# A change to a kernel

A Trainium2 kernel in raw Bass. Each change is traced through the code before it is run; then its result is given, and at the end why.

## The inputs

The reference program's inputs, by name, type and shape:

~~~text
L0_attn_x: float32 [1, 2048, 128]
L0_attn_Wqkv: float32 [128, 384]
L0_attn_bqkv: float32 [384]
L0_attn_Wout: float32 [128, 128]
L0_attn_bout: float32 [128]
L0_ffn_W_up: float32 [64, 1024]
L0_ffn_A_up: float32 [64, 64, 32]
L0_ffn_B_up: float32 [64, 64, 32]
L0_ffn_scale_up: float32 [1]
L0_ffn_bias_up: float32 [4096]
L0_ffn_W_down: float32 [64, 4096]
L0_ffn_A_down: float32 [64, 32, 64]
L0_ffn_B_down: float32 [64, 32, 64]
L0_ffn_scale_down: float32 [1]
L0_ffn_bias_down: float32 [1024]
L1_attn_W_in: float32 [512, 128]
L1_attn_conv_w: float32 [256, 1, 4]
L1_attn_conv_b: float32 [256]
L1_attn_W_B: float32 [64, 256]
L1_attn_W_C: float32 [256, 64]
L1_attn_D_param: float32 [256]
L1_attn_W_out: float32 [128, 256]
L1_attn_ln_gamma: float32 [128]
L1_attn_ln_beta: float32 [128]
L1_ffn_phi_w: float32 [2048, 128]
L1_ffn_phi_b: float32 [2048]
L1_ffn_expert_w: float32 [64, 128, 128]
L1_ffn_expert_b: float32 [64, 128]
~~~

## The kernel

This version passes the check below. Parts that the changes do not touch are left out, as marked.

~~~python
from contextlib import ExitStack
import numpy as np
import concourse.bass as bass
from concourse import mybir
F32 = mybir.dt.float32
BF16 = mybir.dt.bfloat16
I32 = mybir.dt.int32
U32 = mybir.dt.uint32
ALU = mybir.AluOpType
ACT = mybir.ActivationFunctionType
AX_X = mybir.AxisListType.X
P = 128
# ... lines 13 to 32 left out
            self.cleared.append(self.nc.alloc_semaphore(name=f"{self.tag}_{name}"))
            return self.cleared[-1]
        return self.ctx.enter_context(self.nc.semaphore(f"{self.tag}_{name}"))
class Norm:
    def __init__(self, nc, a, name, nt, in_psum=False):
        self.nc, self.nt = nc, nt
        self.dve_tiles = range(0, nt // 2) if in_psum else range(0, nt, 2)
        self.act_tiles = range(nt // 2, nt) if in_psum else range(1, nt, 2)
        self.stats = a.sb(f"{name}_stats", [P, nt, 6])
        self.tmp = a.sb(f"{name}_tmp", [P, 8, nt])
        self.chain = Count(a.sem(f"{name}_chain"))
        self.var_ready = a.sem(f"{name}_var")
        self.std_ready = a.sem(f"{name}_std")
        self.factors = a.sem(f"{name}_factors")
        self.by_dve = a.sem(f"{name}_by_dve")
        self.by_act = a.sem(f"{name}_by_act")
    def tile_stats(self, t, src):
        self.chain.up(self.nc.vector.bn_stats(self.stats[:, t, :], src))
    def variance(self, dve, t0=0, t1=None):
        t1 = self.nt if t1 is None else t1
        v, tmp, st = self.nc.vector, self.tmp, self.stats
        col = lambda k: tmp[:, k, t0:t1]
        self.chain.settle(dve)
        me, mo, se, so = (st[:, t0:t1, k] for k in (1, 4, 2, 5))
        v.tensor_tensor(col(0), me, mo, ALU.add)
        v.tensor_tensor(col(1), me, mo, ALU.subtract)
        self.chain.up(v.tensor_tensor(col(3), se, so, ALU.add))
        self.chain.settle(dve)
        v.tensor_scalar(col(2), col(0), 0.5, None, ALU.mult)
        self.chain.up(v.scalar_tensor_tensor(out=col(4), in0=col(1), scalar=0.25, in1=col(1), op0=ALU.mult, op1=ALU.mult))
        self.chain.up(v.tensor_scalar(col(3), col(3), 1.0 / P, EPS, ALU.mult, ALU.add))
        self.chain.settle(dve)
        v.tensor_tensor(col(5), col(3), col(4), ALU.add).then_inc(self.var_ready, 1)
    def invert(self, dve, t0=0, t1=None, mark=0):
        t1 = self.nt if t1 is None else t1
        v = self.nc.vector
        col = lambda k: self.tmp[:, k, t0:t1]
        dve.wait_ge(self.std_ready, mark + 1)
        self.chain.up(v.reciprocal(col(6), col(7)))
        self.chain.settle(dve)
        v.scalar_tensor_tensor(out=col(1), in0=col(2), scalar=-1.0, in1=col(6), op0=ALU.mult, op1=ALU.mult).then_inc(self.factors, 1)
    def finish(self, dve, t0=0, t1=None, mark=0):
        self.variance(dve, t0, t1)
        self.invert(dve, t0, t1, mark)
    def root(self, act, t0=0, t1=None, mark=0):
        t1 = self.nt if t1 is None else t1
        act.wait_ge(self.var_ready, mark + 1)
        self.nc.scalar.activation(self.tmp[:, 7, t0:t1], self.tmp[:, 5, t0:t1], ACT.Sqrt).then_inc(self.std_ready, 1)
    def scale(self, t, dst, src):
        return self.nc.vector.tensor_scalar(dst, src, self.tmp[:, 2, t:t + 1], self.tmp[:, 6, t:t + 1],
                                            ALU.subtract, ALU.mult)
def scale_on_dve(ln, dst, src):
    for t in ln.dve_tiles:
        ln.scale(t, dst(t), src(t)).then_inc(ln.by_dve, 1)
def scale_on_act(act, ln, dst, src):
    act.wait_ge(ln.factors, 1)
    for t in ln.act_tiles:
        ln.nc.scalar.activation(dst(t), src(t), ACT.Identity, bias=ln.tmp[:, 1, t:t + 1], scale=ln.tmp[:, 6, t:t + 1]).then_inc(ln.by_act, 1)
def tiles_scaled(eng, ln, n):
    eng.wait_ge(ln.by_dve, n // 2)
    eng.wait_ge(ln.by_act, n // 2)
def add_dve_tiles(dve, ln, x, y, done=None):
    for n, t in enumerate(ln.dve_tiles):
        dve.wait_ge(ln.by_dve, n + 1)
        ins = ln.nc.vector.tensor_tensor(x[:, t, :], x[:, t, :], y(t), ALU.add)
        if done is not None:
            ins.then_inc(done, 1)
def add_act_tiles(pool, ln, x, y, done=None):
    for n, t in enumerate(ln.act_tiles):
        pool.wait_ge(ln.by_act, n + 1)
        ins = ln.nc.gpsimd.tensor_tensor(x[:, t, :], x[:, t, :], y(t), ALU.add)
        if done is not None:
            ins.then_inc(done, 1)
def attention(nc, x, c, d):
    H, DH, T = 16, 8, 2048
    NT = T // P
    NG, GH, NP = 4, 4, 8
    NW = NT + 1
    NU = 8
    FLAG, PARTS = 48, 49
# ... lines 113 to 119 stand in the diff
    with ExitStack() as ctx:
        used = []
        a = Alloc(nc, ctx, "at", used)
        psum = a.ps("psum", [P, 8, 512])
        SN, ST, PV, MISC = 0, 3, 6, 7
        qs = a.sb("q_stack", [P, NP, NW * P], BF16)
        ks = a.sb("k_stack", [P, NP, (NT + 2) * P], BF16)
        v9 = a.sb("v_and_one", [P, NT + 2, H, DH + 1])
        a_t = a.sb("attn_t", [P, NW * P])
        wqkv = a.sb("wqkv", [P, 3 * P])
        bqk = a.sb("bqk", [P, 2])
        bv = a.sb("bv", [P, 1])
        wout = a.sb("wout", [P, P])
        bout = a.sb("bout", [1, P])
        bias = a.sb("bias_row", [1, P])
        bias_parts = a.sb("bias_parts", [1, 3, P], BF16)
        bias_rows = a.sb("bias_rows", [3, P], BF16)
        xn = a.sb("xn", [P, NT, P])
        y = xn
        xt = a.sb("xt", [P, T])
        rest = a.sb("rest", [P, 2, 2, 512])
        part = {k: a.sb(f"part_{k}", [P, 2, T], BF16) for k in "hml"}
        ones = a.sb("ones", [3, (NT + 2) * P], BF16)
        flags = a.sb("flags", [1, (NT + 2) * P], BF16)
        mask = a.sb("mask", [P, 2 * P], BF16)
        spare = a.sb("spare", [P, 1])
        masked = a.sb("masked", [P, len(ON_DVE), 2, 2 * P], BF16)
        nm = a.sb("neg_max", [P, 2, 2, 3, NP])
        m_t = a.sb("neg_max_t", [3 * H, 2, P], BF16)
        e = a.sb("exp", [P, NG, GH, 2, P])
        rec = a.sb("rec", [P, H])
        attn = a.sb("attn", [P, H, DH])
        o_sb = a.sb("values_t", [P, NG, P])
        ln, ln_y = Norm(nc, a, "ln_x", NT), Norm(nc, a, "ln_y", NT)
        x_loaded = [a.sem(f"x_loaded_{k}") for k in range(len(GROUPS))]
        ident_loaded, qk_loaded, out_loaded = a.sem("ident_loaded"), a.sem("qk_loaded"), a.sem("out_loaded")
        pads, ones_filled, flags_filled, rows_in, v9_filled = (a.sem(k) for k in ("pads", "ones_filled", "flags_filled", "rows_in", "v9_filled"))
        consts, pv_zeroed = a.sem("consts"), a.sem("pv_zeroed")
        tp_done, xt_ready, q_done, k_done, v_done, hi_ready, rest_ready, mid_ready, low_ready, v_ready = (a.sem(k) for k in (
            "tp_psum", "xt_ready", "q_psum", "k_psum", "v_psum", "hi_ready", "rest_ready", "mid_ready", "low_ready", "v_ready"))
        stacked = [a.sem(f"stacked_{k}") for k in range(len(STACKS))]
        bias_done, bias_ready, bias_in = a.sem("bias_psum"), a.sem("bias_ready"), a.sem("bias_in")
        sn_done, sn_free, nch, mt_done, mt_ready = (a.sem(k) for k in ("sn_psum", "sn_free", "neg_max_chain", "mt_psum", "mt_ready"))
        proj_done = a.sem("proj_psum")
        nm_in = [a.sem(f"nm_in_{k}") for k in range(2)]
        st_done, exp_done, sel_done, pv_done, o_ready, on_done, rec_ready, norm_done, at_done, at_ready, y_ready = (a.sem(k) for k in (
            "st_psum", "exp_done", "sel_done", "pv_psum", "values_sbuf", "values_psum", "rec_ready", "norm_done", "at_psum", "at_ready", "y_ready"))
        misc_bf = psum[0:3 * H, MISC, 0:64].bitcast(BF16)
        head = lambda m, i: (m % 2, 2 * (m // 2) + i)
        other = lambda m: m ^ 1
        def nat_unit(w, m):
            return NU * w + m
        with nc.Block() as block:
            @block.sync
            def _(sp):
                rows = d["x"].rearrange("(t p) c -> p t c", p=P)
                sp.dma_start(x[:, 0:4, :], rows[:, 0:4, :]).then_inc(x_loaded[0], 16)
                sp.dma_start(c["ident"][:, :], d["ident"]).then_inc(ident_loaded, 16)
                sp.dma_start(wqkv[:, :], d["wqkv"]).then_inc(qk_loaded, 16)
                sp.dma_start(bqk[:, :], d["bqk"]).then_inc(qk_loaded, 16)
                for k in (1, 2):
                    t0, t1 = GROUPS[k]
                    sp.dma_start(x[:, t0:t1, :], rows[:, t0:t1, :]).then_inc(x_loaded[k], 16)
                sp.dma_start(bv[:, :], d["bv"]).then_inc(out_loaded, 16)
                sp.dma_start(wout[:, :], d["wout"]).then_inc(out_loaded, 16)
                sp.dma_start(bout[:, :], d["bout"].rearrange("(a n) -> a n", a=1)).then_inc(out_loaded, 16)
                sp.wait_ge(ones_filled, 1)
                sp.wait_ge(pads, 1)
                sp.wait_ge(flags_filled, 1)
                for half in range(2):
                    p0 = 64 * half
                    sp.dma_start(ks[p0 + FLAG:p0 + FLAG + 1, :, :], flags[:, :].unsqueeze(1).broadcast_to([1, NP, (NT + 2) * P])).then_inc(rows_in, 16)
                    sp.dma_start(ks[p0 + PARTS:p0 + PARTS + 3, :, :], ones[:, :].unsqueeze(1).broadcast_to([3, NP, (NT + 2) * P])).then_inc(rows_in, 16)
                    sp.dma_start(qs[p0 + FLAG:p0 + FLAG + 1, :, :], ones[0:1, 0:NW * P].unsqueeze(1).broadcast_to([1, NP, NW * P])).then_inc(rows_in, 16)
                def stack(group, kind):
                    r0, r1 = STACKS[group]
                    sp.wait_ge({"h": hi_ready, "m": mid_ready, "l": low_ready}[kind], 2 * r1 // 512)
                    for which, (dst, terms, pad) in enumerate(((qs, TERMS_Q, 64), (ks, TERMS_K, P))):
                        for n, k in enumerate(terms):
                            if k == kind:
# ... lines 200 to 209 stand in the diff
            def _(g):
                nc.gpsimd.memset(flags[:, P:(NT + 1) * P], 0.0)
                nc.gpsimd.memset(flags[:, 0:P], NEG)
                nc.gpsimd.memset(flags[:, (NT + 1) * P:], NEG).then_inc(flags_filled, 1)
                nc.gpsimd.memset(qs[:, :, 0:64], 0.0)
                nc.gpsimd.memset(qs[:, :, NT * P + 64:], 0.0)
                nc.gpsimd.memset(ks[:, :, 0:P], 0.0)
                nc.gpsimd.memset(ks[:, :, (NT + 1) * P:], 0.0).then_inc(pads, 1)
                ch = Count(consts)
                nc.gpsimd.memset(c["identb"][:, :], 0.0)
                ch.up(nc.gpsimd.memset(mask[:, :], 0.0))
                ch.settle(g)
                ch.up(nc.gpsimd.affine_select(out=c["identb"][:, :], in_=c["identb"][:, :], compare_op=ALU.not_equal,
                                              fill=1.0, base=0, pattern=[[-1, P]], channel_multiplier=1))
                ch.up(nc.gpsimd.affine_select(out=mask[:, :], in_=mask[:, :], compare_op=ALU.is_ge, fill=NEG, base=0, pattern=[[1, 2 * P]], channel_multiplier=-1))
                ch.settle(g)
                ch.up(nc.gpsimd.affine_select(out=mask[:, :], in_=mask[:, :], compare_op=ALU.is_ge, fill=NEG, base=P, pattern=[[-1, 2 * P]], channel_multiplier=1))
                def parts(w):
                    g.wait_ge(sn_free, NU * w + NU)
                    t = nm[:, w % 2]
                    high = lambda k: t[:, :, k, :].bitcast(BF16).rearrange("p r (h b) -> p r h b", b=2)[:, :, :, 1]
                    nc.gpsimd.tensor_tensor(t[:, :, 1, :], t[:, :, 0, :], high(0), ALU.subtract).then_inc(nch, 1)
                    g.wait_ge(nch, 2 * w + 1)
                    nc.gpsimd.tensor_tensor(t[:, :, 2, :], t[:, :, 1, :], high(1), ALU.subtract).then_inc(nch, 1)
                parts(0)
                parts(1)
                for w in range(NW):
                    for gr in range(NG):
                        g.wait_ge(exp_done, NU * w + 2 * gr + 2)
                        nc.gpsimd.affine_select(out=e[:, gr, :, 0, :], in_=e[:, gr, :, 0, :], compare_op=ALU.is_ge,
                                                fill=0.0, base=0, pattern=[[0, GH], [-1, P]], channel_multiplier=1)
                        nc.gpsimd.affine_select(out=e[:, gr, :, 1, :], in_=e[:, gr, :, 1, :], compare_op=ALU.is_ge,
                                                fill=0.0, base=0, pattern=[[0, GH], [1, P]], channel_multiplier=-1).then_inc(sel_done, 1)
                    if w + 2 < NW:
                        parts(w + 2)
                for t in range(0, 12):
                    if t < 6:
                        g.wait_ge(ln_y.by_dve, t + 1)
                    else:
                        g.wait_ge(ln_y.by_act, t - 5)
                    nc.gpsimd.tensor_tensor(x[:, t, :], x[:, t, :], y[:, t, :], ALU.add)
            @block.vector
            def _(dve):
                v = nc.vector
                v.memset(v9[:, :, :, :], 1.0).then_inc(v9_filled, 1)
                v.memset(ones[:, :], 1.0).then_inc(ones_filled, 1)
                def scale_x(t0, t1):
                    for t in range(t0, t1, 2):
                        ln.scale(t, xn[:, t, :], x[:, t, :]).then_inc(ln.by_dve, 1)
                def stats(k):
                    dve.wait_ge(x_loaded[k], 16)
                    for t in range(*GROUPS[k]):
                        ln.tile_stats(t, x[:, t, :])
                    ln.variance(dve, *GROUPS[k])
                def split(ch):
                    r0, r1 = CHUNKS[ch]
                    n = r1 - r0
                    for w in range(2):
                        src = psum[:, (2, 4)[w] + ch % 2, 0:n]
                        dve.wait_ge(hi_ready, 2 * ch + w + 1)
                        if ch >= 2:
                            dve.wait_ge(low_ready, 2 * ch + w - 3)
                        v.scalar_tensor_tensor(out=rest[:, ch % 2, w, 0:n], in0=src, scalar=bqk[:, w:w + 1], in1=part["h"][:, w, r0:r1],
                                               op0=ALU.add, op1=ALU.subtract).then_inc(rest_ready, 1)
                    for w in range(2):
                        dve.wait_ge(mid_ready, 2 * ch + w + 1)
                        v.tensor_tensor(part["l"][:, w, r0:r1], rest[:, ch % 2, w, 0:n], part["m"][:, w, r0:r1], ALU.subtract).then_inc(low_ready, 1)
                def maxima(w, m):
                    n = nat_unit(w, m)
                    if m == 0 and w >= 2:
                        dve.wait_ge(mt_done, w - 1)
                    dve.wait_ge(sn_done, n + 1)
                    r, j = head(other(m), 0)
                    if m in ON_DVE:
                        if w >= 1:
                            dve.wait_ge(sn_free, NU * (w - 1) + m + 1)
                        for i in range(2):
                            last = v.tensor_tensor_reduce(out=masked[:, ON_DVE.index(m), i, :], in0=psum[:, SN + n % 3, 256 * i:256 * i + 256], in1=mask[:, :], scale=-1.0, scalar=3.0e38,
                                                          op0=ALU.add, op1=ALU.min, accum_out=nm[:, w % 2, r, 0, j + i:j + i + 1])
                        last.then_inc(sn_free, 1)
# ... lines 290 to 314 left out
                for ch in range(1, NCH):
# ... lines 316 to 325 left out
                dve.wait_ge(v_ready, NCH)
                v.memset(psum[:, PV, :], 0.0).then_inc(pv_zeroed, 1)
                dve.wait_ge(consts, 4)
# ... lines 329 to 331 left out
                for s in range(NW):
                    for m in range(NU):
                        if s + 2 < NW:
# ... lines 335 to 339 left out
                    if s == NW - 2:
# ... lines 341 to 345 left out
                norm(NW - 1)
# ... lines 347 to 356 left out
            @block.scalar
            def _(act):
                def scale_x(k):
                    act.wait_ge(ln.factors, k + 1)
                    for t in range(GROUPS[k][0] + 1, GROUPS[k][1], 2):
                        nc.scalar.activation(xn[:, t, :], x[:, t, :], ACT.Identity, bias=ln.tmp[:, 1, t:t + 1], scale=ln.tmp[:, 6, t:t + 1]).then_inc(ln.by_act, 1)
                def take_x(ch):
                    r0, r1 = CHUNKS[ch]
                    act.wait_ge(tp_done, ch + 1)
                    nc.scalar.copy(xt[:, r0:r1], psum[:, ch % 2, 0:r1 - r0]).then_inc(xt_ready, 1)
                def high(ch):
                    r0, r1 = CHUNKS[ch]
                    for w in range(2):
                        act.wait_ge((q_done, k_done)[w], ch + 1)
                        nc.scalar.activation(part["h"][:, w, r0:r1], psum[:, (2, 4)[w] + ch % 2, 0:r1 - r0], ACT.Identity, bias=bqk[:, w:w + 1], scale=1.0).then_inc(hi_ready, 1)
                def middle(ch):
                    r0, r1 = CHUNKS[ch]
                    for w in range(2):
                        act.wait_ge(rest_ready, 2 * ch + w + 1)
                        nc.scalar.copy(part["m"][:, w, r0:r1], rest[:, ch % 2, w, 0:r1 - r0]).then_inc(mid_ready, 1)
                def take_v(ch):
                    r0, r1 = CHUNKS[ch]
                    act.wait_ge(v_done, ch + 1)
                    if ch == 0:
                        act.wait_ge(v9_filled, 1)
                    nc.scalar.copy(v9[:, 1 + r0 // P:1 + r1 // P, :, 0:DH], psum[:, 6 + ch % 2, 0:r1 - r0].rearrange("p (t h e) -> p t h e", h=H, e=DH)).then_inc(v_ready, 1)
                ln.root(act, *GROUPS[0], 0)
                scale_x(0)
                take_x(0)
                ln.root(act, *GROUPS[1], 1)
                act.wait_ge(qk_loaded, 32)
                high(0)
                scale_x(1)
                middle(0)
                take_x(1)
                ln.root(act, *GROUPS[2], 2)
                take_v(0)
                high(1)
                scale_x(2)
                middle(1)
                for ch in range(2, NCH):
                    take_x(ch)
                    take_v(ch - 1)
                    high(ch)
                    middle(ch)
                take_v(NCH - 1)
                def exps(w, m):
                    n = NU * w + m
                    act.wait_ge(st_done, n + 1)
                    if w >= 1:
                        act.wait_ge(pv_done, NG * (w - 1) + m // 2 + 1)
                    nc.scalar.activation(e[:, m // 2, 2 * (m % 2):2 * (m % 2) + 2, :, :].rearrange("p h j q -> p (h j q)"), psum[:, ST + n % 3, :], ACT.Exp, scale=scale).then_inc(exp_done, 1)
                def take_maxima(w):
                    act.wait_ge(mt_done, w + 1)
                    if w >= 2:
                        act.wait_ge(nm_in[w % 2], 32 * (w // 2))
                    nc.scalar.copy(m_t[:, w % 2, :], misc_bf).then_inc(mt_ready, 1)
                    act.wait_ge(mt_ready, w + 1)
                    for half in range(2):
                        p0 = 64 * half + PARTS
                        act.dma_start(qs[p0:p0 + 3, :, w * P:w * P + P], m_t[24 * half:24 * half + 24, w % 2, :]).then_inc(nm_in[w % 2], 16)
                def take_values(w):
                    act.wait_ge(pv_done, NG * w + NG)
                    if w >= 1:
                        act.wait_ge(on_done, w)
                    nc.scalar.copy(o_sb[:, :, :].rearrange("p g q -> p (g q)"), psum[:, PV, :]).then_inc(o_ready, 1)
                def take_attn(w):
                    act.wait_ge(at_done, w + 1)
                    nc.scalar.copy(a_t[:, w * P:w * P + P], psum[:, MISC, 0:P]).then_inc(at_ready, 1)
                def scale_y(t0, t1):
                    for t in range(t0, t1):
                        nc.scalar.activation(y[:, t, :], y[:, t, :], ACT.Identity, bias=ln_y.tmp[:, 1, t:t + 1], scale=ln_y.tmp[:, 6, t:t + 1]).then_inc(ln_y.by_act, 1)
                def take_y(t):
                    act.wait_ge(proj_done, t + 1)
                    nc.scalar.copy(y[:, t, :], psum[:, MISC, P:2 * P]).then_inc(y_ready, 1)
                take_maxima(0)
                for s in range(NW):
                    for m in range(NU):
                        exps(s, m)
                        if m == 1 and s >= 2:
# ... lines 437 to 443 stand in the diff
                    if s == NW - 2:
                        ln_y.root(act, 0, 12, 0)
                take_attn(NW - 2)
                act.wait_ge(ln_y.factors, 1)
                scale_y(6, 12)
                nc.scalar.activation(spare[:, :], ln_y.tmp[:, 5, 0:1], ACT.Sqrt)
                take_values(NW - 1)
                take_y(NT - 2)
                take_attn(NW - 1)
                take_y(NT - 1)
                ln_y.root(act, 12, NT, 1)
                act.wait_ge(ln_y.factors, 2)
                scale_y(14, NT)
            @block.tensor
            def _(pe):
                def keep_warm(n, bank=5):
                    for _ in range(n):
                        nc.tensor.matmul(psum[:, bank, :].rearrange("p (k n) -> p k n", k=4), c["identb"][:, :], c["identb"][:, :].unsqueeze(1).broadcast_to([P, 4, P]), start=True, stop=True)
                def transposes(ch):
                    r0, r1 = CHUNKS[ch]
                    tiles_scaled(pe, ln, r1 // P)
                    if ch >= 2:
                        pe.wait_ge(xt_ready, ch - 1)
                    for t in range(r0 // P, r1 // P):
                        last = nc.tensor.transpose(psum[:, ch % 2, P * t - r0:P * t - r0 + P], xn[:, t, :], c["ident"][:, :])
                    last.then_inc(tp_done, 1)
                def project_qk(ch):
                    r0, r1 = CHUNKS[ch]
                    pe.wait_ge(xt_ready, ch + 1)
                    for w in range(2):
                        if ch >= 2:
                            pe.wait_ge(rest_ready, 2 * ch + w - 3)
                        nc.tensor.matmul(psum[:, (2, 4)[w] + ch % 2, 0:r1 - r0], wqkv[:, w * P:w * P + P], xt[:, r0:r1], start=True, stop=True).then_inc((q_done, k_done)[w], 1)
                def project_v(ch):
                    r0, r1 = CHUNKS[ch]
                    if ch >= 2:
                        pe.wait_ge(v_ready, ch - 1)
                    for t in range(r0 // P, r1 // P):
                        last = nc.tensor.matmul(psum[:, 6 + ch % 2, P * t - r0:P * t - r0 + P], xt[:, P * t:P * t + P], wqkv[:, 2 * P:3 * P], start=True, stop=True)
                    last.then_inc(v_done, 1)
                def open_natural(w, m):
                    n = nat_unit(w, m)
                    if m == 0:
                        last_tile = min(w + 1, NT)
                        for ch, (r0, r1) in enumerate(STACKS):
                            if r0 < last_tile * P <= r1:
                                pe.wait_ge(stacked[ch], 16 * 24)
                    if n >= 3:
                        pe.wait_ge(sn_free, n - 2)
                    if m not in ON_DVE:
                        nc.tensor.matmul(psum[:, SN + n % 3, :].rearrange("p (i k) -> p i k", i=2), c["identb"][:, :], mask[:, :].unsqueeze(1).broadcast_to([P, 2, 2 * P]), start=True, stop=False)
                def natural(w, m, i):
                    n = nat_unit(w, m)
                    r, j = head(other(m), i)
                    rows = slice(64 * r, 64 * r + PARTS)
                    return nc.tensor.matmul(psum[:, SN + n % 3, 256 * i:256 * i + 256], qs[rows, j, w * P:w * P + P], ks[rows, j, w * P:w * P + 2 * P], start=(m in ON_DVE), stop=(m in ON_DVE or i == 1))
                def open_transposed(w, m):
                    n = NU * w + m
                    if m == 0:
                        pe.wait_ge(nm_in[w % 2], 32 * (w // 2 + 1))
                    if n >= 3:
                        pe.wait_ge(exp_done, n - 2)
                def transposed(w, m, i, b):
                    n = NU * w + m
                    r, j = head(m, i)
                    rows = slice(64 * r, 64 * r + PARTS + 3)
                    return nc.tensor.matmul(psum[:, ST + n % 3, 256 * i + P * b:256 * i + P * b + P], ks[rows, j, (w + b) * P:(w + b) * P + P], qs[rows, j, w * P:w * P + P], start=True, stop=True)
                def naturals(w, m):
                    open_natural(w, m)
                    natural(w, m, 0)
                    natural(w, m, 1).then_inc(sn_done, 1)
                def scores(s, m):
                    open_transposed(s, m)
                    if s + 2 < NW:
                        open_natural(s + 2, m)
                    else:
                        pe.wait_ge(sn_free, NU * NW)
                        keep_warm(1, SN + m % 3)
                    for i in range(2):
                        if s + 2 < NW:
                            n = natural(s + 2, m, i)
                        for b in range(2):
                            t = transposed(s, m, i, b)
                    t.then_inc(st_done, 1)
                    if s + 2 < NW:
                        n.then_inc(sn_done, 1)
# ... lines 530 to 535 stand in the diff
                            h = GH * g + 2 * (k % 2) + k // 2
                            last = nc.tensor.matmul(psum[32 * k:32 * k + DH + 1, PV, P * g:P * g + P], v9[:, w + b, h, :], e[:, g, k, b, :], start=(b == 0), stop=(b == 1))
                    last.then_inc(pv_done, 1)
                def maxima_t(w):
                    pe.wait_ge(nch, 2 * w + 2)
                    if w == 1:
                        pe.wait_ge(mt_ready, 1)
                    if w >= 3:
                        pe.wait_ge(at_ready, w - 2)
                    nc.tensor.transpose(misc_bf, nm[:, w % 2, :, :, :].rearrange("p r k h -> p (r k h)").bitcast(BF16).rearrange("p (n b) -> p n b", b=2)[:, :, 1], c["identb"][:, :]).then_inc(mt_done, 1)
                def values_nat(w):
                    pe.wait_ge(o_ready, w + 1)
                    pe.wait_ge(mt_ready, min(w + 3, NW))
                    if w >= 2:
                        pe.wait_ge(y_ready, w - 1)
                    for g in range(NG):
                        last = nc.tensor.transpose(psum[:, MISC, P * g:P * g + P], o_sb[:, g, :], c["ident"][:, :])
                    last.then_inc(on_done, 1)
                def attn_t(w):
                    pe.wait_ge(norm_done, w + 1)
                    nc.tensor.transpose(psum[:, MISC, 0:P], attn[:, :, :].rearrange("p h d -> p (h d)"), c["ident"][:, :]).then_inc(at_done, 1)
                def project(t):
                    pe.wait_ge(at_ready, t + 2)
                    pe.wait_ge(mt_ready, min(t + 5, NW))
                    if t == 0:
                        pe.wait_ge(bias_in, 16)
                    col = 64 + P * t
                    nc.tensor.matmul(psum[:, MISC, P:2 * P], ones[:, 0:P], bias_rows[:, :], start=True, stop=False)
                    nc.tensor.matmul(psum[:, MISC, P:2 * P], a_t[:, col:col + P], wout[:, :], start=False, stop=True).then_inc(proj_done, 1)
                pe.wait_ge(ident_loaded, 16)
                transposes(0)
                pe.wait_ge(qk_loaded, 32)
                project_qk(0)
                transposes(1)
                project_v(0)
                project_qk(1)
                for ch in range(2, NCH):
                    transposes(ch)
# ... lines 574 to 579 stand in the diff
                pe.wait_ge(xt_ready, NCH)
                pe.wait_ge(rest_ready, 2 * NCH)
# ... lines 582 to 588 stand in the diff
                        keep_warm(1, ST + m % 3)
                        if w == 1 and m == 1:
                            maxima_t(0)
                for s in range(NW):
                    for m in range(NU):
                        scores(s, m)
                        if m == 0 and s >= 1:
                            values(s - 1, 2)
                        if m == 1 and s >= 2:
# ... lines 598 to 604 stand in the diff
                        if m == 5 and s >= 3:
                            project(s - 3)
                        if m == 6:
                            values(s, 1)
                        if m == 7 and s >= 1:
                            values_nat(s - 1)
                attn_t(NW - 2)
                values(NW - 1, 2)
                keep_warm(4, SN)
                values(NW - 1, 3)
                project(NT - 2)
                keep_warm(3, SN)
                values_nat(NW - 1)
                keep_warm(4, SN)
                attn_t(NW - 1)
                keep_warm(2, SN)
                project(NT - 1)
        nc.clear_and_free_semaphores(used)
        nc.all_engine_barrier()
def kmoe(nc, x, c, d):
    T, R, E, D1, F1, K = 256, 8, 64, 32, 64, 2
    NT, G, N, W = 16, 64, 128, 512
    NB, UB = 4, 16
    NCH, ND = 8, 8
    with ExitStack() as ctx:
        a = Alloc(nc, ctx, "ff")
        psum = a.ps("psum", [P, 8, W])
        h = a.sb("h", [P, F1, N])
        x4 = a.sb("x_blocks", [P, G, P])
        gb = a.sb("b_taken", [P, G * P])
        ga = a.sb("a_taken", [P, G * P])
        tb = a.sb("b_up", [P, F1, 2 * D1])
        ta = a.sb("a_up", [P, F1, 2 * D1])
        wup = a.sb("w_up", [P, R, E])
        wdn = a.sb("w_down", [P, F1, E])
        bias_up = a.sb("bias_up", [P, F1])
        bias_dn = a.sb("bias_down", [P, D1])
        scales = a.sb("scales", [P, 2])
        ids = a.sb("expert_ids", [P, E])
        halves = a.sb("half_sum", [P, E])
        zeros = a.sb("zeros", [P, P])
        lg = a.sb("logits", [P, 2, E])
        lgt = a.sb("logits_t", [P, 2, N])
        mx = a.sb("top_values", [P, 2, 8])
        ix = a.sb("top_index", [P, 2, 8], U32)
        ef = a.sb("experts", [P, 2, K])
        dv = a.sb("gap", [P, 2])
        ev = a.sb("gap_exp", [P, 2])
        pr = a.sb("probs", [P, K, 2])
        oh = a.sb("one_hot", [P, 2, 2, 2, E])
        oht = a.sb("one_hot_t", [P, 2, 2, N])
        yb = a.sb("y_block", [P, 2, 8, 2, D1])
        ln, ln_y = Norm(nc, a, "ln_x", NT), Norm(nc, a, "ln_y", NT)
        flat = h[:, :, :].rearrange("p o n -> p (o n)")
        xt = flat[:, 0:T * R]
        xn = flat[:, T * R:2 * T * R].rearrange("p (t n) -> p t n", t=NT)
        gb_up = gb[:, :].rearrange("p (g k n) -> p g k n", k=K, n=F1)
        ga_up = ga[:, :].rearrange("p (g k n) -> p g k n", k=K, n=F1)
        gb_dn = gb[:, :].rearrange("p (n k b) -> p n k b", k=K, b=D1)
        ga_dn = ga[:, :].rearrange("p (n k b) -> p n k b", k=K, b=D1)
        tb_flat, ta_flat = tb[:, :, :].rearrange("p n j -> p (n j)"), ta[:, :, :].rearrange("p n j -> p (n j)")
        z = ta_flat.rearrange("p (u g k n) -> p u g k n", u=2, g=16, k=K)
        vs = ta_flat.rearrange("p (u s n k b) -> p u s n k b", u=4, s=2, n=8, k=K)
        bdn = tb_flat[:, 0:D1 * F1].rearrange("p (b n) -> p b n", b=D1)
        adn = tb_flat[:, D1 * F1:].rearrange("p (b n) -> p b n", b=D1)
        y_rows = x4[:, 0:NT, :]
        oht_up = oht[:, :, :, :].rearrange("p a k (m g) -> p a k m g", m=2)
        up_loaded, small_loaded, b_loaded, a_loaded, wdn_loaded, dn_loaded = (a.sem(k) for k in (
            "w_up_loaded", "small_loaded", "b_up_loaded", "a_up_loaded", "w_down_loaded", "down_loaded"))
        zero_ready, x4_zero, x4_part, halves_ready = (a.sem(k) for k in ("zeros_ready", "x_blocks_zero", "x_blocks_part", "half_sum_ready"))
        tp_done, xt_act, xt_dve, lg_done = (a.sem(k) for k in ("xt_psum", "xt_by_act", "xt_by_dve", "logits_psum"))
        rch = Count(a.sem("route_chain"))
        gap_ready, exp_ready, oh_ready, oh_tp, oht_act, oht_dve = (a.sem(k) for k in (
            "gap_ready", "gap_exp_ready", "one_hot_ready", "one_hot_psum", "one_hot_t_by_act", "one_hot_t_by_dve"))
        got, took_act, took_dve = (a.sem(k) for k in ("taken_psum", "taken_by_act", "taken_by_dve"))
        z_done, z_ready, h_done, hb_ready, gelu_done = (a.sem(k) for k in ("z_psum", "z_ready", "h_psum", "h_biased", "gelu_done"))
        lgt_done, lgt_act, lgt_dve, lg_nat = (a.sem(k) for k in ("logits_t_psum", "logits_t_by_act", "logits_t_by_dve", "logits_nat_psum"))
        got_dn, dn_act, dn_dve = (a.sem(k) for k in ("down_taken_psum", "down_taken_by_act", "down_taken_by_dve"))
        v_done, v_ready, y_done, y_ready, nat_done, y_added = (a.sem(k) for k in ("v_psum", "v_ready", "y_psum", "y_ready", "y_rows_psum", "y_added"))
        def up_evac(u):
# ... lines 685 to 692 left out
        with nc.Block() as block:
# ... lines 694 to 718 left out
            def _(dve):
# ... lines 720 to 767 left out
                route(0, psum[:, 4, 0:2 * E].rearrange("p (t e) -> p t e", t=2), lambda kind, k, t: oh[:, kind, k, t, :])
# ... lines 769 to 783 left out
                route(1, psum[:, 4, 0:2 * E].rearrange("p (t e) -> p t e", t=2), lambda kind, k, s: oh[:, kind, s, k, :])
# ... lines 785 to 899 left out
            def _(pe):
                t_ = nc.tensor
                def keep_warm(n):
                    for _ in range(n):
                        t_.matmul(psum[:, 7, :].rearrange("p (k n) -> p k n", k=4), c["identb"][:, :], c["identb"][:, :].unsqueeze(1).broadcast_to([P, 4, P]), start=True, stop=True)
                keep_warm(13)
                for ch in range(4):
# ... lines 907 to 910 left out
                    if ch % 2 == 1:
                        keep_warm(3)
# ... lines 913 to 920 left out
                def route(n):
                    for kind in range(2):
                        keep_warm((8, 3)[kind])
                        pe.wait_ge(oh_ready, 2 * n + kind + 1)
                        for m in range(2):
                            last = t_.transpose(psum[:, 5 + kind, P * m:P * m + P], oh[:, kind, m, :, :].rearrange("p k e -> p (k e)"), c["ident"][:, :])
# ... lines 927 to 1051 left out
                for ch in range(NCH):
                    second_down(ch)
                    if ch + 2 < NCH:
# ... lines 1055 to 1058 left out
def ssm(nc, x, c, d, s):
    T, NT, NC, W = 2048, 16, 4, 512
    NB, S, K = 2, 64, 4
    with ExitStack() as ctx:
# ... lines 1063 to 1084 left out
        loaded, tp_done, xt_ready = (a.sem(s) for s in ("loaded", "tp_done", "xt_ready"))
# ... lines 1086 to 1094 left out
        with nc.Block() as block:
# ... lines 1096 to 1106 left out
            def _(pe):
# ... lines 1108 to 1113 left out
                def project(ch):
                    pe.wait_ge(xt_ready, ch + 1)
# ... lines 1116 to 1143 left out
                pe.wait_ge(xt_ready, NC)
# ... lines 1145 to 1159 left out
            def _(act):
                ln_x.root(act)
                scale_on_act(act, ln_x, lambda t: xn[:, t, :], lambda t: x[:, t, :])
                for ch in range(NC):
                    act.wait_ge(tp_done, ch + 1)
                    nc.scalar.copy(xt[:, W * ch:W * ch + W], psum[:, 4 + ch, :]).then_inc(xt_ready, 1)
# ... lines 1166 to 1301 left out
def soft_moe(nc, x, c, d, s, out):
    T, NT, NE, NS, NL = 2048, 16, 64, 32, 2
    W = 512
    SL = NE * NS
    HALF = SL // 2
    U = 2 * NT
    NJ, NCH = SL // P, T // W
    NC = NJ * NCH
    LEAD = 24
    with ExitStack() as ctx:
# ... lines 1312 to 1337 left out
        tp_done, xt_ready, l_done, lc_ready, slot_maxed, maxed, sub_done, exp_done, summed, r_ready, d_ready, x_done = (a.sem(k) for k in (
            "tp_done", "xt_ready", "l_psum", "l_ready", "slot_maxed", "maxed", "sub_done", "exp_done", "summed", "r_ready", "d_ready", "x_psum"))
# ... lines 1340 to 1352 left out
        with nc.Block() as block:
            @block.sync
            def _(sp):
# ... lines 1356 to 1358 left out
                for ch in range(NCH - 1):
# ... lines 1360 to 1363 left out
                sp.wait_ge(o_ready, NCH)
                store(14, 16)
                sp.wait_ge(stored, 16 * (NCH + 1))
# ... lines 1367 to 1404 left out
            def _(pe):
# ... lines 1406 to 1410 left out
                def logits(u):
                    z, hf = u // 2, u % 2
                    if z % 4 == 0 and hf == 0:
                        pe.wait_ge(xt_ready, z // 4 + 1)
# ... lines 1415 to 1419 left out
                def gather(u):
                    z, hf = u // 2, u % 2
                    if u == 0:
                        pe.wait_ge(xt_ready, 4)
# ... lines 1424 to 1543 left out
                for m in range(NC):
                    if n < NC:
                        ahead(1)
                    if m == NC - LEAD:
                        total(NCH - 1)
                    if m == NC - LEAD + 2:
                        spread(NCH - 1)
# ... lines 1551 to 1553 left out
                out_natural(NCH - 1)
            @block.scalar
            def _(act):
                def scale_x(tiles, group):
                    act.wait_ge(ln.factors, group + 1)
                    for t in tiles:
                        nc.scalar.activation(xn[:, t, :], x[:, t, :], ACT.Identity, bias=ln.tmp[:, 1, t:t + 1], scale=ln.tmp[:, 6, t:t + 1]).then_inc(ln.by_act, 1)
                def take_x(q):
                    act.wait_ge(tp_done, q + 1)
                    nc.scalar.activation(xt[:, W * q:W * q + W], psum[:, 4 + q, :], ACT.Identity, bias=s["one"][:, 0:1], scale=1.0).then_inc(xt_ready, 1)
# ... lines 1564 to 1622 left out
                for ch in range(2, NCH):
# ... lines 1624 to 1626 left out
            def _(dve):
# ... lines 1628 to 1720 left out
                for ch in range(NCH):
# ... lines 1722 to 1726 left out
                finish(NCH - 1)
                dve.wait_ge(ln_o.by_dve, NT - 2)
                v.tensor_tensor(x[:, 12:14, :], x[:, 12:14, :], y[:, 12:14, :], ALU.add).then_inc(o_last, 1)
def sandwich(nc, args, out):
    with ExitStack() as ctx:
        a = Alloc(nc, ctx, "all")
        x = a.sb("x", [P, 16, P])
        consts = dict(ident=a.sb("ident", [P, P]), identb=a.sb("ident_bf16", [P, P], BF16))
        attention(nc, x, consts, args)
        kmoe(nc, x, consts, args)
# ... lines 1737 to 1740 left out
        ssm(nc, x, consts, args, slots)
        soft_moe(nc, x, consts, args, slots, out)
def kernel(**inputs):
# ... lines 1744 to 1751 left out
    laid = {
# ... lines 1753 to 1756 left out
        "bqk": np.stack([first["bqkv"][128 * k:128 * k + 128].reshape(8, 2, 8).transpose(1, 2, 0).reshape(128) for k in range(2)], axis=1),
# ... lines 1758 to 1785 left out
    for name, v in laid.items():
        arrays["in_" + name] = np.ascontiguousarray(v)
        args[name] = nc.dram_tensor("in_" + name, v.shape, F32, kind="ExternalInput").ap()
    out = nc.dram_tensor("out_rows", [2048, 128], F32, kind="ExternalOutput").ap()
# ... lines 1790 to 1792 left out
~~~

## The check

Each version is built for the chip and then run in the instruction-level simulator with its race detector on. The run must end, and the outputs must be finite and agree with the reference within bounds. A version can fail by a data race, a semaphore race, a deadlock, NaN or inf, wrong values, a read of memory that it has not written, or a refusal by the build. The simulator fills memory that was never written with NaN and refuses most reads of bytes that still belong to an earlier tile.

## Change 1, to the kernel above

~~~diff
--- before.py
+++ after.py
@@ -113,7 +113,7 @@
     ON_DVE = (0, 2, 4, 6)
     TERMS_Q, TERMS_K = "hhhmml", "hmlhmh"
     CHUNKS = ((0, 512), (512, 1024), (1024, 1536), (1536, 2048))
-    STACKS = ((0, 512), (512, 2048))
+    STACKS = CHUNKS
     GROUPS = ((0, 4), (4, 8), (8, NT))
     NCH = len(CHUNKS)
     scale = DH ** -0.5
@@ -200,10 +200,9 @@
                                 for half in range(2):
                                     p0 = 64 * half + DH * n
                                     sp.dma_start(dst[p0:p0 + DH, :, pad + r0:pad + r1], part[k][64 * half:64 * half + 64, which, r0:r1]).then_inc(stacked[group], 16)
-                for kind in "hml":
-                    stack(0, kind)
-                for kind in "hml":
-                    stack(1, kind)
+                for group in range(len(STACKS)):
+                    for kind in "hml":
+                        stack(group, kind)
                 sp.wait_ge(bias_ready, 6)
                 sp.dma_start(bias_rows[:, :], bias_parts[:, :, :].rearrange("a k n -> a (k n)")).then_inc(bias_in, 16)
             @block.gpsimd
@@ -437,7 +436,7 @@
                             take_attn(s - 2)
                         if m == 2 and s >= 1:
                             take_values(s - 1)
-                        if m == 3 and s + 1 < NW:
+                        if m == (3 if s >= 2 else 1) and s + 1 < NW:
                             take_maxima(s + 1)
                         if m == 5 and s >= 3:
                             take_y(s - 3)
@@ -530,6 +529,8 @@
                 def values(w, g):
                     if g == 0 and w >= 1:
                         pe.wait_ge(o_ready, w)
+                    if g == 0 and w == 0:
+                        pe.wait_ge(pv_zeroed, 1)
                     pe.wait_ge(sel_done, NG * w + g + 1)
                     for b in range(2):
                         for k in range(GH):
@@ -574,6 +575,8 @@
                     project_v(ch - 1)
                     project_qk(ch)
                 project_v(NCH - 1)
+                pe.wait_ge(xt_ready, NCH)
+                keep_warm(8, 0)
                 pe.wait_ge(out_loaded, 48)
                 pe.wait_ge(v_ready, NCH)
                 nc.tensor.matmul(psum[0:1, 7, 0:P], bv[:, 0:1], wout[:, :], start=True, stop=True).then_inc(bias_done, 1)
@@ -582,7 +585,6 @@
                 pe.wait_ge(consts, 4)
                 pe.wait_ge(pads, 1)
                 pe.wait_ge(rows_in, 96)
-                pe.wait_ge(pv_zeroed, 1)
                 for w in range(2):
                     for m in range(NU):
                         naturals(w, m)
@@ -598,7 +600,7 @@
                             attn_t(s - 2)
                         if m == 2 and s >= 1:
                             values(s - 1, 3)
-                        if m == 3 and s + 1 < NW:
+                        if m == (3 if s >= 2 else 1) and s + 1 < NW:
                             maxima_t(s + 1)
                         if m == 4:
                             values(s, 0)
~~~

### Trace

1. Hunks in order.
 - `STACKS = CHUNKS`: stacking groups go from 2 to 4; semaphores `stacked[0..3]`, columns of `qs` and `ks`.
 - SP loop: `stack(group, kind)` for 4 groups × "hml".
 - ACT: `take_maxima(s + 1)` moves from m=3 to m=1 for s=0 and 1; touches `m_t`, bank 7 (MISC), `mt_done`, `mt_ready`, `nm_in`.
 - PE `values`: adds a wait on `pv_zeroed` at w=0, g=0; bank 6 (PV).
 - PE prologue: adds `pe.wait_ge(xt_ready, NCH)` and `keep_warm(8, 0)`; bank 0 and `c["identb"]`.
 - PE: removes the wait on `pv_zeroed` ahead of the naturals.
 - PE: `maxima_t(s + 1)` moves from m=3 to m=1 for s=0 and 1.

2. Do the new `stacked` counts match their waits? Each group issues `TERMS_Q` (6) plus `TERMS_K` (6), times 2 halves, which is 24 DMAs of 16, or 384. `pe.wait_ge(stacked[ch], 16 * 24)` needs 384, so only the full total passes, and each group has its own semaphore. The producer wait `2 * r1 // 512` gives 2, 4, 6, 8; `hi_ready`, `mid_ready` and `low_ready` each get two increments per chunk and reach 8. These counts agree.

3. Does each window wait for the right chunk? Window w reads `ks` columns 128w to 128w+256, tokens up to 128(w+1), and `qs` up to token 128w+64. `last_tile = min(w + 1, NT)`: w=0 gives 128, group 0; w=3 gives 512, group 0; w=4 gives 640, group 1; w=8 gives 1152, group 2; w=12 gives 1664, group 3; w=16 gives 2048, group 3. Windows run upward, so lower groups were waited for already. For w=3, `ks` columns 384 to 640 all lie in group 0's 128 to 640, and `qs` 384 to 512 in its 64 to 576. A later group's write cannot land in a window being read.

4. Do the extra stack writes meet the `nm_in` DMAs in `qs`? Those write rows 49 to 51 of each half, while stacks write rows 0 to 47. They are disjoint. 2 more

5. Can the earlier `maxima_t` deadlock? At s=0, m=1, `maxima_t(1)` waits `nch` ≥ 4, which `parts(1)` supplies after `sn_free` ≥ 16; PE has issued naturals 0 to 15 before the loop. Its `mt_ready` ≥ 1 comes from `take_maxima(0)`, which ACT runs ahead of its loop. At s=1, m=1, `maxima_t(2)` waits `nch` ≥ 6, from `parts(2)`. That needs `sn_free` ≥ 24 (naturals of window 2, issued in `scores(0, 0..7)`) and Pool's selects of window 0 (`exp_done` ≥ 8, after `scores(0, 7)`). Nothing in PE's s=1, m=2..3 is required. ACT reaches `take_maxima(2)` after `exps(1, 1)`, which needs `pv_done` ≥ 1, from `values(0, 0)` at s=0, m=4. No cycle shows. From s=2 the place is m=3, as before.

6. Can `maxima_t(2)` overwrite `misc_bf` while ACT still copies window 1's maxima? `scores(1, 0)` precedes it and waits `nm_in[1]` ≥ 32; those DMAs are issued after `act.wait_ge(mt_ready, w + 1)`, so the copy has finished. `values_nat(0)` at s=1, m=7 waits `mt_ready` ≥ 3, so `take_maxima(2)` is over. Bank 7 stays ordered.

7. What did the removed `pv_zeroed` wait cover? It guarded bank 6 against DVE's memset. Between its old and new place PE writes banks 0 to 5 and 7 only. The first PV write is `values(0, 0)` at s=0, m=4, and it now waits `pv_zeroed` ≥ 1. Bank reuse by the naturals remains guarded by `xt_ready` ≥ 4 (banks 0, 1) and `rest_ready` ≥ 8 (banks 2 to 5). For bank 7, `take_v(3)` is covered by `v_ready`. DVE's bias reading is in left-out lines, but the first later write, `maxima_t(0)`, follows `nch` ≥ 2, hence DVE's window 0 maxima. Bank 6 closes on the new line in `values`.

8. Is bank 0 free for `keep_warm(8, 0)`? Its last reader is `take_x(2)`, and `pe.wait_ge(xt_ready, NCH)` requires all four copies. The next writer, `natural(0, 0, ...)`, is on PE itself with `start=True`, and nobody reads the warm-up output. The bank is clear.

9. Is the operand `c["identb"]` written before that call? `keep_warm` passes `c["identb"][:, :]` as stationary and moving operand. Pool writes it: `nc.gpsimd.memset(c["identb"][:, :], 0.0)`, then the `affine_select` with `fill=1.0`, which raises `consts` to 2. PE's only wait on this is `pe.wait_ge(consts, 4)`, which stands in the later hunk, after the bias matmul. The new call precedes it. The other attention calls to `keep_warm` come after that wait.

10. Does some other chain order Pool before this read? PE has waited `ident_loaded`, `ln.by_dve`, `ln.by_act`, `xt_ready`, `qk_loaded`, `rest_ready` and `v_ready`.
 - `xt_ready` comes from ACT after `tp_done`, which is PE's own.
 - The `ln` semaphores come from DVE and ACT, which depend on `x_loaded`; SP issues those loads before its waits on `pads` and `flags_filled`.
 - `v9_filled`, awaited by ACT, is a DVE memset.
 - `split` waits only on `hi_ready`, `mid_ready` and `low_ready`, and ACT's `high` and `middle` on PE and DVE.
 - Printed DVE waits on `consts` only after `pv_zeroed`, beyond the prologue. A few DVE prologue lines are left out; no printed line there brings in Pool.

 The wait on `rows_in`, which does descend from Pool's `pads`, also comes later, and even `pads` precedes the identity writes in Pool's queue. The engines are independent and synchronise only through semaphores, per the Trainium skill's architecture page. So eight matmuls read SBUF that Pool's memset and `affine_select` write with no order between them.

11. Could it show as something else first? The warm-up result is never consumed: `natural(0, 0, 0)` starts bank 0 afresh, so wrong values or NaN would not spread to outputs. A read before any write is possible only if Pool is later than PE; Pool's short run of memsets probably finishes during the projections. The missing order exists on every schedule.

12. Weighing: stacking groups, moved maxima and the `pv_zeroed` wait hold. The one fault is the warm-up reading `identb` ahead of `consts`, certain by the printed ordering. The forecast is that the race detector reports PE's read against Pool's write. The remaining doubt is a left-out DVE line that might order Pool.

Verdict before the run: it fails with a data race (chance of passing: 5 in 100).

### Result

The version failed with a data race.

~~~text
RaceCondition: Single-core race (core 0)
READ(all_ident_bf16) without proper synchronization with prior op WRITE(all_ident_bf16) which is Pool instruction #15, but this READ is only synchronized with Pool instructions through #4.
Prior Instruction I-192 :  PL TensorScalarAffineSelect out=[dt.bfloat16@all_ident_bf16_set:[[128, 128], [1, 128]]] in=[R[Pool_val_1065353216_193], dt.bfloat16@all_ident_bf16_set:[[128, 128], [1, 128]]] base=0 pattern=[[-1, 128]] channel_multiplier=1 compare_op=AluOpType.not_equal fill_value=nan  update:S[at_consts]++1
Current Instruction I-1984 :  PE Matmult wait:S[at_xt_ready]>=4 out=[dt.float32@at_psum_set:[[4096, 128], [1, 512]]] in=[dt.bfloat16@all_ident_bf16_set:[[128, 128], [0, 4], [1, 128]], dt.bfloat16@all_ident_bf16_set:[[128, 128], [1, 128]]] start_tensor_calc=True stop_tensor_calc=True tile_size=(128, 128) tile_position=(0, 0) 
~~~

## Trying a fix

Step 9 found it: I-1984 is `keep_warm(8, 0)` under `at_xt_ready` ≥ 4, and I-192, Pool instruction #15, is the `affine_select` on `identb`; PE is synchronised only through #4. PE needs `consts` before the call. Count 4 is already used and leaves no later increment outstanding.

~~~diff
--- before.py
+++ after.py
@@ -577,4 +577,5 @@
                 project_v(NCH - 1)
                 pe.wait_ge(xt_ready, NCH)
+                pe.wait_ge(consts, 4)
                 keep_warm(8, 0)
                 pe.wait_ge(out_loaded, 48)
~~~

The wait orders both Pool writes of `identb` before all eight matmuls. Pool raises `consts` to 4 before `parts(0)`, waiting only on its own `consts`, so no deadlock follows; the later wait becomes redundant. No count or space changes. The remaining risk is a second fault that the first hid, in the four stack groups, the earlier `maxima_t` or the moved `pv_zeroed` wait. Their printed orders agree, so a pass is likely. Chance of passing: 88 in 100.

The patched version passed the check.

The pass confirms that the wait orders Pool's writes of `identb` before the warm-up matmuls, in the simulator only, as the patched version was not run on a chip. It cures the fault. Count 4 also holds the warm-up for the two mask selects, which it does not read; the later wait is redundant on PE. No part of the change is given up, and no other printed attention call precedes the wait.

## Why change 1 failed

The Trainium skill's architecture page gives the rule: engines run in parallel and order only through semaphores. Before the change, `pe.wait_ge(consts, 4)` preceded every attention `keep_warm`.

On a chip the results would probably be unharmed (not run): the warm-up output in bank 0 is never read, and `natural(0, 0, ...)` overwrites both halves of the bank with `start=True`. The PSUM page says that such a matmul clears the bits and overwrites.

The trace in hindsight. The trace's forecast was right. Step 9 decided it, and step 10 closed the other routes. Recounted and holding: 24 DMAs or 384 per stacking group, 59 then 61 semaphores, `nch` thresholds 4 and 6, `consts` at 2 after the identity's select.

Step 10 left the hidden DVE prologue lines open; the message settles that they do not order this write. Step 7's remark on DVE's bias reading rested on left-out lines. The patched version passed with the stacking groups, the moved maxima and the moved `pv_zeroed` wait in place, so their clearances drew no objection in the simulator, though no run tested them one by one. The trace named no second fault, and none showed.

To carry over. When a filler or warm-up matmul is inserted earlier in an engine's stream, check that a wait, on the producer of its operands or on a chain of waits that leads back to that producer, comes before it, even when its output is thrown away; a wait that frees the output bank need not say anything about the inputs.
